# A change to a kernel

A Trainium2 kernel in raw Bass. Each change is traced through the code before it is run; then its result is given, and at the end why.

## The inputs

The reference program's inputs, by name, type and shape:

~~~text
r_user_idx: int32 [2048]
r_context_idx: int32 [2048, 3]
L0_rec_edge_index: int32 [2, 200000]
L0_rec_user_emb: float32 [12500, 64]
L0_rec_service_emb: float32 [12500, 64]
L0_rec_W1: float32 [64, 128]
L0_rec_att_src1: float32 [2, 64]
L0_rec_att_dst1: float32 [2, 64]
L0_rec_b1: float32 [128]
L0_rec_W2: float32 [128, 64]
L0_rec_att_src2: float32 [1, 64]
L0_rec_att_dst2: float32 [1, 64]
L0_rec_b2: float32 [64]
L0_rec_fc_w: float32 [256, 12500]
L0_rec_fc_b: float32 [12500]
~~~

## The kernel

This version passes the check below. Parts that the changes do not touch are left out, as marked.

~~~python
from contextlib import ExitStack, contextmanager
import numpy as np
import concourse.bass as bass
from concourse import mybir
F32 = mybir.dt.float32
F32R = mybir.dt.float32r
I32 = mybir.dt.int32
BF16 = mybir.dt.bfloat16
ALU = mybir.AluOpType
ACT = mybir.ActivationFunctionType
AX = mybir.AxisListType
P = 128
NODES = 12500
EDGES = 200000
D = 64
HEADS1, HEADS2 = 2, 1
BATCH = 2048
CTX = 3
# ... lines 19 to 26 left out
COLS = 2048
# ... lines 28 to 30 left out
IN_PARTS = 125
# ... lines 32 to 37 left out
ROWS = 64
GROUPS = 2 * (-(-(EDGES + NODES) // (P * ROWS * 2)))
TILES = GROUPS * ROWS
CHUNK = 4
# ... lines 42 to 46 left out
GRANULE = 4
# ... lines 48 to 51 left out
PER_TILE = P // GRANULE
SHIFTS = PER_TILE + 2
BATCHES2 = TILES // P
GROUPS2 = TILES // ROWS2
BLOCKS = TILES // P
GRANULES = P * COLS // GRANULE
REG_BATCH = 32
SLOTS = 4
# ... lines 60 to 62 left out
class Mem:
    def __init__(self, nc, stack, stage):
        self.nc, self.stack, self.stage = nc, stack, stage
    def sbuf(self, name, shape, dtype=F32):
        return self.stack.enter_context(self.nc.sbuf_tensor(f"{self.stage}_{name}", shape, dtype))
    def psum(self, name, shape, dtype=F32):
        return self.stack.enter_context(self.nc.psum_tensor(f"{self.stage}_{name}", shape, dtype))
# ... lines 70 to 74 left out
    def did(self, ins):
        ins.then_inc(self.sem, 1)
        self.n += 1
        return self.n
    def settle(self, n=None):
        self.eng.wait_ge(self.sem, self.base + (self.n if n is None else n))
    def then(self, ins):
        self.did(ins)
        self.settle()
def as_float(bits):
    return float(np.array(bits, np.int32).view(np.float32))
def weights_and_sort(nc, dram, keep):
    with ExitStack() as stack:
# ... lines 88 to 99 left out
        nodes = m.sbuf("nodes", [IN_PARTS, per, D])
# ... lines 101 to 132 left out
        ident = keep["ident"]
# ... lines 134 to 167 left out
        def _(sp):
            sp.dma_start(idx[:, :], dram["ctx_idx"].rearrange("(p t) c -> p (t c)", p=P)).then_inc(idx_in, 16)
            sp.dma_start(dst[:, :], dram["edges"][1].rearrange("(p c) -> p c", p=IN_PARTS)).then_inc(edges_in, 16)
            sp.dma_start(src[:, :], dram["edges"][0].rearrange("(p c) -> p c", p=IN_PARTS)).then_inc(edges_in, 16)
# ... lines 172 to 240 left out
        def _(act):
            act.wait_ge(prepared, 2)
            nc.scalar.copy(w1t[:, 0, :], ps_w1t[:, 0:D])
            nc.scalar.copy(w1t[:, 1, :], ps_w1t[:, 0:D]).then_inc(prepared, 1)
            nc.scalar.copy(w2t[:, :], ps_w2t[0:D, 0:P]).then_inc(prepared, 1)
# ... lines 246 to 252 left out
            for n, at in enumerate(range(0, pairs_of, batch)):
# ... lines 254 to 257 left out
                nc.scalar.copy(node_t[:, n % 2, 0:size], turned_nodes[n % 2][:, 0:size]).then_inc(nodes_copied, 1)
# ... lines 259 to 262 left out
            for n in range(1, PART_BITS + 1):
# ... lines 264 to 270 left out
                for h in range(banks // 2):
                    act.wait_ge(after_turn, turned_before + banks + back_order.index(banks // 2 + h) + 1)
                    nc.scalar.copy(upper[:, bank(h)], turned[:, bank(banks // 2 + h)]).then_inc(upper_ready, 1)
        @block.tensor
        def _(pe):
# ... lines 276 to 282 left out
            nc.tensor.transpose(ps_w1t[:, 0:D], w1[:, :], ident[0:D, 0:D]).then_inc(prepared, 1)
            nc.tensor.transpose(ps_w2t[0:D, 0:P], keep["w2ext"][:, 0:D], ident[:, :]).then_inc(prepared, 1)
# ... lines 285 to 292 left out
            nc.tensor.matmul(ps_count[:, 1, 0:1], keep["before"][:, :], asked_until[:, P - 1:P], start=True, stop=True
                             ).then_inc(counted, 1)
# ... lines 295 to 313 left out
            for n in range(PART_BITS):
                for way, order in enumerate((range(banks), back_order)):
                    for i, b in enumerate(order):
                        pe.wait_ge(before_turn, (2 * n + way) * banks + i + 1)
                        for c in range(b * BANK // P, (b + 1) * BANK // P):
# ... lines 319 to 322 left out
                            last = nc.tensor.transpose(out, inp, ident[:, :])
                        last.then_inc(after_turn, 1)
        @block.vector
        def _(dve):
            v = nc.vector
            mine = Steps(dve, step)
            edge_cols = slice(EDGE_AT, COLS)
            bits_a = key_a[0:IN_PARTS, :].bitcast(I32)
            def onehot_lookups():
# ... lines 332 to 342 left out
                look.then(v.tensor_scalar(keep["before"][:, :], keep["lane"][:, :], part_float[:, 0:1], None,
                                          ALU.is_gt))
                for to, of in ((onehot_low, low), (onehot_high, high)):
                    look.did(v.tensor_tensor(to[:, :, :], keep["lane"][:, :].unsqueeze(1).to_broadcast([P, looks, P]),
                                             of[:, :].unsqueeze(2).to_broadcast([P, looks, P]), ALU.is_equal))
# ... lines 348 to 367 left out
            def join_loops(keys):
# ... lines 369 to 372 left out
                mine.then(v.tensor_tensor(keys[0:LOOP_PARTS, LOOP_AT:LOOP_AT + P].bitcast(I32), loop_ids[:, :],
# ... lines 374 to 379 left out
            def compare(to, low, high, lower, upper_part):
                mine.did(v.tensor_tensor(to[lower], low, high, ALU.min))
                return v.tensor_tensor(to[upper_part], low, high, ALU.max)
            def pairs(x, dist):
                return x.rearrange("p (m t d) -> p m t d", t=2, d=dist)
            LOW, HIGH = (slice(None), slice(None), 0, slice(None)), (slice(None), slice(None), 1, slice(None))
            def exchange(to, of, dist):
                a = pairs(of[:, :], dist)
                mine.did(compare(pairs(to[:, :], dist), a[LOW], a[HIGH], LOW, HIGH))
                mine.settle()
            def exchange_then_turn(to, of, dist):
                for b in back_order:
                    a = pairs(of[:, bank(b)], dist)
                    compare(pairs(to[:, bank(b)], dist), a[LOW], a[HIGH], LOW, HIGH).then_inc(before_turn, 1)
            def exchange_turned(to, n, dist):
                for b in range(banks):
                    dve.wait_ge(upper_ready, (n - 1) * (banks + banks // 2) + b + 1)
                    high = upper[:, bank(b, BANK // 2)].rearrange("p (m d) -> p m d", d=dist)
                    mine.did(compare(pairs(to[:, bank(b)], dist), pairs(turned[:, bank(b)], dist)[LOW], high,
                                     LOW, HIGH))
                mine.settle()
            def exchange_turned_back(to, n):
                for h in range(banks // 2):
                    dve.wait_ge(upper_ready, (n - 1) * (banks + banks // 2) + banks + h + 1)
                    dve.wait_ge(after_turn, (2 * n - 1) * banks + back_order.index(h) + 1)
                    mine.did(compare(to, turned[:, bank(h)], upper[:, bank(h)],
                                     (slice(None), bank(h)), (slice(None), bank(banks // 2 + h))))
                mine.settle()
            at, other = key_a, key_b
            for k in range(1, COL_BITS):
                blocks = (COLS - START_OF[k]) >> k
# ... lines 411 to 429 left out
            for k in range(COL_BITS, COL_BITS + PART_BITS + 1):
# ... lines 431 to 434 left out
                else:
# ... lines 436 to 438 left out
                    of = turned
                    for j in reversed(range(n)):
                        to = key_b if (j % 2 == 0) else key_a
                        if of is turned:
                            exchange_turned(to, n, 1 << j)
                        elif j:
                            exchange(to, of, 1 << j)
                        else:
                            exchange_then_turn(to, of, 1 << j)
                        of = to
# ... lines 449 to 451 left out
                for j in reversed(range(COL_BITS)):
                    to = key_a if (at is not key_a) else key_b
                    if at is turned:
                        exchange_turned_back(to, n)
                    else:
                        exchange(to, at, 1 << j)
                    at = to
            assert at is key_a
            dve.sem_inc(sorted_keys, 1)
def index_tiles(nc, dram, keep, m, scratch, ps_free, rows_now, rows_copied):
    parts = [(0, 1), (1, BLOCKS)]
    at = [6 * COLS]
# ... lines 464 to 466 left out
    def tiles_of(x):
        return x.rearrange("p (b e) -> p b e", b=BLOCKS)
    keys = tiles_of(room(BLOCKS * (P + 2)).bitcast(I32))
    node = tiles_of(room(BLOCKS * (P + 2)))
    field, loop, row = (tiles_of(room(BLOCKS * P)) for _ in range(3))
    singles = tiles_of(room(BLOCKS * P).bitcast(I32))
    marks = room(3 * BLOCKS * P // 2).bitcast(BF16).rearrange("p (x b e) -> p x b e", x=3, b=BLOCKS)
# ... lines 474 to 476 left out
    rows_turned = m.sem("rows_turned")
    rows_out = m.sem("rows_out")
    places_out = m.sem("places_out")
# ... lines 480 to 495 left out
    def tensor(pe):
        for n, (lo, hi) in enumerate(parts):
            pe.wait_ge(rows_ready, n + 1)
            for b in range(lo, hi):
# ... lines 500 to 513 stand in the diff
        mine = Steps(dve, step)
        for n, (lo, hi) in enumerate(parts):
            keys_now, node_now, field_now, loop_now, row_now = (x[:, lo:hi, :] for x in (keys, node, field, loop, row))
            starts, ends, others = (marks[:, x, lo:hi, :] for x in range(3))
            own = node_now[:, :, 1:P + 1]
            dve.wait_ge(keys_in[n], 16)
            mine.then(v.tensor_scalar(field_now.bitcast(I32), keys_now[:, :, 1:P + 1], 1, FIELD,
# ... lines 521 to 523 left out
            mine.then(v.tensor_copy(row_now, field_now.bitcast(I32)))
            mine.then(v.tensor_scalar(loop_now, row_now, 0.0, None, ALU.is_equal))
            mine.did(v.tensor_scalar(others, loop_now, -NEG, NEG, ALU.mult, ALU.add))
# ... lines 527 to 529 left out
            mine.did(v.tensor_tensor(loop_now, own, node_now[:, :, 1:2].to_broadcast([P, hi - lo, P]), ALU.subtract))
            dve.wait_ge(step, mine.n - 1)
            for half in range(2):
                of = slice(half * ROWS, half * ROWS + 1)
                mine.did(v.tensor_copy(singles[of, lo:hi, :], row[of, lo:hi, :]))
            mine.did(v.tensor_tensor(starts, own, node_now[:, :, 0:P], ALU.not_equal))
            mine.did(v.tensor_tensor(ends[:, :, ::-1], own, node_now[:, :, 2:P + 2], ALU.not_equal))
            mine.settle()
            mine.did(v.tensor_scalar(starts, starts, NEG, None, ALU.mult))
            mine.did(v.tensor_scalar(ends, ends, NEG, None, ALU.mult))
            mine.settle()
# ... lines 541 to 553 stand in the diff
            "singles_out": singles_out}
def index_asked(nc, dram, keep, m, room, marks_of):
    def words(n, dtype=F32):
        at[0] += n
# ... lines 558 to 560 left out
    more, code = (words(SHIFTS * GRANULE, I32) for _ in range(2))
    codes = words(SHIFTS * GRANULE)
    row_bits, need_bits, count_bits = (words(P, I32) for _ in range(3))
    row, need, until, place, loop = (words(P) for _ in range(5))
    marks = words(3 * P // 2, BF16).rearrange("p (x e) -> p x e", x=3)
    first = words(1)
    turned, turned_first = keep["ps_node"][:, 0:2 * P], keep["ps_node"][0:1, 2 * P:3 * P]
# ... lines 568 to 574 left out
    own = slice(GRANULE, GRANULE + P)
    steps = Steps(None, step)
    def sync(sp, b):
        if b:
            sp.wait_ge(copied, b)
            sp.dma_start(more, bass.AP(tensor=dram["granules"].tensor, offset=b * P * P - GRANULE,
                                       ap=[[P, P], [1, SHIFTS * GRANULE]])).then_inc(more_in, 16)
# ... lines 582 to 586 left out
    def vector(dve, b):
        v = nc.vector
        mine = steps
        mine.eng = dve
# ... lines 591 to 600 left out
        mine.did(v.tensor_copy(row, row_bits))
        mine.settle()
        mine.did(v.tensor_copy(need, need_bits))
        mine.did(v.tensor_copy(until, count_bits))
# ... lines 605 to 608 left out
        mine.did(v.tensor_tensor(first, until[:, 0:1], need[:, 0:1], ALU.subtract))
        mine.did(v.tensor_tensor(loop, marks[:, 0, :], need, ALU.mult))
        mine.settle()
        mine.did(v.scalar_tensor_tensor(out=place, in0=until, scalar=first, in1=need,
                                        op0=ALU.subtract, op1=ALU.mult))
        mine.did(v.tensor_scalar(marks[:, 2, :], loop, -NEG, NEG, ALU.mult, ALU.add))
# ... lines 615 to 619 left out
        tiles = slice(b * P, (b + 1) * P)
        mine.did(v.tensor_copy(keep["rows"][:, tiles], turned[:, 0:P]))
        mine.did(v.tensor_copy(keep["places"][:, tiles], turned[:, P:2 * P]))
        mine.then(v.tensor_copy(keep["window"][0:1, tiles], turned_first))
        dve.sem_inc(copied, 1)
    def tensor(pe, b):
# ... lines 626 to 628 left out
        nc.tensor.transpose(turned[:, 0:P], row, keep["ident"][:, :])
        nc.tensor.transpose(turned[:, P:2 * P], place, keep["ident"][:, :])
        nc.tensor.transpose(turned_first, first, keep["ident"][:, :]).then_inc(turned_all, 1)
# ... lines 632 to 643 left out
def clamp_indices(v, mine, idx, place, below):
    mine.then(v.tensor_copy(place[:, :], idx[:, :]))
    mine.then(v.tensor_scalar(below[:, :], place[:, :], 0.0, float(NODES), ALU.is_lt, ALU.mult))
    mine.then(v.tensor_tensor(place[:, :], place[:, :], below[:, :], ALU.add))
    mine.then(v.tensor_scalar(place[:, :], place[:, :], 0.0, float(NODES - 1), ALU.max, ALU.min))
def choose_granules(nc, dram, keep, m, scratch, ps_free, marked, clear):
    per = COLS // GRANULE
    centre = per // 2
    def wide(n, dtype=F32):
# ... lines 653 to 660 stand in the diff
    above, below = (room[:, n * size:(n + 1) * size].rearrange("p (s t) -> p s t", s=SHIFTS) for n in range(2))
    granule, granules_until = (keep["nodes_now"][:, n, :] for n in range(2))
    spare = keep["nodes_now"][:, 2, :].bitcast(BF16).rearrange("p (t g) -> p t g", t=2)
    centred = m.sbuf("centred", [P, per], BF16)
    late = m.sbuf("late", [1, EARLY])
    chunk_at = m.sbuf("chunk_at", [1, EARLY * CHUNK])
    few = m.sbuf("few", [P, 8])
    few_bits = m.sbuf("few_bits", [P, 4], I32)
    parts = m.sbuf("parts", [P, 4], BF16)
# ... lines 670 to 676 stand in the diff
    all_ids = m.sbuf("all_ids", [P, SHIFTS])
    ps_choose = keep["ps_node"]
    ps_offset, ps_limit, ps_totals = ps_choose[:, 0:1], ps_choose[:, 1:2], ps_choose[:, 2:4]
    ps_parts = ps_choose[:, 8:8 + 4 * SHIFTS].rearrange("p (s c) -> p s c", c=4)
# ... lines 681 to 684 left out
    scanned = m.sem("scanned")
    fields_ready = m.sem("fields_ready")
    converted = m.sem("converted")
# ... lines 688 to 700 left out
    def sync_keys(sp):
        sp.dma_start(keys, dram["keys"][1:1 + P * COLS].rearrange("(p c) -> p c", p=P)).then_inc(keys_in, 16)
# ... lines 703 to 705 left out
    def gpsimd(pool):
        nc.gpsimd.iota(wanted[:, :], [[1, SHIFTS]], base=-1, channel_multiplier=PER_TILE,
                       allow_small_or_imprecise_dtypes=True).then_inc(consts, 1)
    def fetch(pool):
        pool.wait_ge(chosen_ready, 1)
        pool.wait_ge(granules_out, 16)
        for n in range(SHIFTS):
# ... lines 713 to 715 left out
        pool.wait_ge(chosen_in, 16 * SHIFTS)
    def tensor(pe):
        pe.wait_ge(scanned, 1)
        nc.tensor.matmul(ps_offset, keep["before"][:, :], until[:, COLS - 1:COLS], start=True, stop=True)
        nc.tensor.transpose(ps_line, state[:, COLS - 1:COLS], keep["ident"][:, :]).then_inc(turned, 1)
# ... lines 721 to 723 left out
        nc.tensor.matmul(ps_totals[:, 0:1], keep["before"][:, :], granules_until[:, per - 1:per], start=True, stop=True)
# ... lines 725 to 727 left out
        pe.wait_ge(onehots_ready, 1)
        for n in range(SHIFTS):
            t = nc.tensor.matmul(ps_parts[:, n, :], above[:, n, :], parts[:, :], start=True, stop=True)
        t.then_inc(parts_ready, 1)
# ... lines 732 to 750 stand in the diff
        mine = Steps(dve, step)
        dve.wait_ge(keys_in, 16)
        mine.did(v.tensor_scalar(low, keys, (1 << NODE_AT) - 1, None, ALU.bitwise_and))
        mine.did(v.tensor_scalar(edge, keys, 1, FIELD, ALU.logical_shift_right, ALU.bitwise_and))
        mine.did(v.tensor_scalar(node, keys, NODE_AT, FIELD, ALU.logical_shift_right, ALU.bitwise_and))
        mine.settle()
        mine.did(v.tensor_scalar(asks, low, 0.0, None, ALU.is_equal))
        mine.did(v.tensor_scalar(loops, low, 1.0, None, ALU.is_le))
        mine.did(v.tensor_scalar(others, low, 1.0, None, ALU.is_gt))
        mine.settle()
        dve.sem_inc(fields_ready, 1)
        marked(dve)
        mine.did(v.tensor_tensor_scan(state, others, asks, 0.5, ALU.mult, ALU.add))
        mine.did(v.tensor_tensor_scan(until, asks, asks, 0.0, ALU.add, ALU.max))
        mine.settle()
        dve.sem_inc(scanned, 1)
        mine.did(v.memset(line[:, 2, :], 0.0))
        mine.then(v.tensor_copy(late[:, :], keep["window"][:, :].rearrange("o (g r) -> o g r", r=ROWS)[:, LAG:, 0]))
        mine.then(v.scalar_tensor_tensor(out=late[:, :], in0=keep["lane"][0:1, 0:EARLY], scalar=-float(CHUNK * P),
                                         in1=late[:, :], op0=ALU.mult, op1=ALU.add))
        mine.did(v.tensor_scalar(chunk_at[:, :], keep["lane"][0:1, 0:EARLY * CHUNK], -float(P), float(WIDTH - P),
                                 ALU.mult, ALU.add))
        mine.then(v.tensor_scalar(late[:, :], late[:, :], float(CHUNK * P), None, ALU.is_lt))
        mine.then(v.tensor_tensor(chunk_at[:, :].rearrange("o (c b) -> o c b", b=CHUNK),
                                  chunk_at[:, :].rearrange("o (c b) -> o c b", b=CHUNK),
                                  late[:, :].unsqueeze(2).to_broadcast([1, EARLY, CHUNK]), ALU.mult))
        mine.then(v.scalar_tensor_tensor(out=keep["chunk_at"][:, :], in0=keep["lane"][0:1, 0:EARLY * CHUNK],
                                         scalar=float(P), in1=chunk_at[:, :], op0=ALU.mult, op1=ALU.add))
        mine.then(v.tensor_reduce(late[:, 0:1], late[:, :], AX.X, ALU.max))
        mine.then(v.tensor_scalar(late[:, 0:1], late[:, 0:1], float(GRANULES), None, ALU.mult))
        dve.wait_ge(turned, 1)
        mine.did(v.tensor_scalar(line[:, 0, 0:P], ps_line, 0.5, None, ALU.is_equal))
        mine.did(v.tensor_scalar(line[:, 1, 0:P], ps_line, 1.0, None, ALU.is_equal))
        mine.did(v.tensor_scalar(few[:, 0:1], ps_offset, 2.0, None, ALU.mult))
        mine.settle()
# ... lines 786 to 797 stand in the diff
        mine.settle()
        mine.did(v.tensor_scalar(packed, code, NODE_BITS, None, ALU.logical_shift_left))
        mine.then(v.tensor_scalar(granule, granule, few[:, 0:1], None, ALU.subtract))
        mine.did(v.tensor_tensor(packed, packed, row, ALU.bitwise_or))
        mine.did(v.tensor_tensor_scan(granules_until, granule, granule, 0.0, ALU.add, ALU.max))
        mine.settle()
# ... lines 804 to 810 stand in the diff
        mine.did(v.tensor_copy(few_bits[:, 0:1], few[:, 2:3]))
        mine.did(v.memset(parts[:, 3:4], 1.0))
        mine.did(v.tensor_scalar(few[:, 5:6], few[:, 3:4], float(P * PER_TILE), None, ALU.is_gt))
        mine.settle()
        mine.did(v.tensor_scalar(few_bits[:, 1:2], few_bits[:, 0:1], 6, None, ALU.arith_shift_right))
        mine.did(v.tensor_scalar(few_bits[:, 2:3], few_bits[:, 0:1], 63, None, ALU.bitwise_and))
        for n in range(2):
            mine.did(v.tensor_scalar(bounds[:, n, :], keep["lane"][:, 0:SHIFTS], -1.0, few[:, 2 + 2 * n:3 + 2 * n],
                                     ALU.mult, ALU.add))
        mine.settle()
        mine.did(v.tensor_copy(parts[:, 0:2], few_bits[:, 1:3]))
        dve.wait_ge(consts, 1)
        mine.did(v.tensor_scalar(few[:, 6:7], wanted[:, 1:2], 1.0 / PER_TILE, None, ALU.mult))
        mine.settle()
# ... lines 825 to 831 stand in the diff
        dve.sem_inc(onehots_ready, 1)
        dve.wait_ge(parts_ready, 1)
        mine.then(v.scalar_tensor_tensor(out=bounds[:, 1, :], in0=ps_parts[:, :, 0], scalar=64.0, in1=wanted[:, :],
                                         op0=ALU.mult, op1=ALU.subtract))
        mine.then(v.tensor_tensor(bounds[:, 1, :], ps_parts[:, :, 1], bounds[:, 1, :], ALU.add))
        mine.then(v.tensor_scalar(bounds[:, 0, :], bounds[:, 1, :], -1.0, 0.5 - centre, ALU.mult, ALU.add))
        dve.sem_inc(bounds_ready, 1)
        mine.did(v.tensor_copy(valid[:, :], ps_parts[:, :, 3]))
        mine.did(v.tensor_scalar(ids[:, :], ps_parts[:, :, 2], float(per), per / 2 - (GRANULES - 1), ALU.mult, ALU.add))
        mine.did(v.tensor_scalar(all_ids[:, :], wanted[:, :], 0.0, float(GRANULES), ALU.is_lt, ALU.mult))
# ... lines 842 to 845 left out
        last = 7 * COLS + SHIFTS * P
        clear(dve, 0, 7 * COLS)
        clear(dve, last, HEADS1 * WIDTH)
        dve.wait_ge(ranked, SHIFTS)
        clear(dve, 7 * COLS, last)
        mine.then(v.scalar_tensor_tensor(out=ids[:, :], in0=counts[:, :], scalar=0.5, in1=ids[:, :],
                                         op0=ALU.mult, op1=ALU.add))
        mine.then(v.tensor_tensor(ids[:, :], ids[:, :], valid[:, :], ALU.mult))
        mine.then(v.tensor_scalar(ids[:, :], ids[:, :], float(GRANULES - 1), few[:, 7:8], ALU.add, ALU.mult))
        mine.then(v.scalar_tensor_tensor(out=keep["chosen"][:, :], in0=all_ids[:, :], scalar=few[:, 5:6],
                                         in1=ids[:, :], op0=ALU.mult, op1=ALU.add))
        mine.then(v.scalar_tensor_tensor(out=few[:, 6:7], in0=few[:, 3:4], scalar=few[:, 7:8], in1=few[:, 5:6],
                                         op0=ALU.mult, op1=ALU.add))
        size_of = ROWS2 * PER_TILE
        mine.then(v.scalar_tensor_tensor(out=few_bits[:, 3:4], in0=few[:, 5:6], scalar=float(TILES * PER_TILE - 1),
                                         in1=few[:, 6:7], op0=ALU.mult, op1=ALU.add))
        mine.then(v.tensor_scalar(few_bits[:, 3:4], few_bits[:, 3:4], float(size_of - 1), None, ALU.add))
# ... lines 863 to 883 left out
def node_updates(nc, dram, keep, m, acc):
    size = CHUNK * P
    rows_first = m.sbuf("rows_now", [P, CHUNK, ROW2])
    rooms = [(keep["ps_node"], keep["nodes_now"], rows_first)]
# ... lines 888 to 897 left out
    rows_copied = m.sem("rows_copied")
    stored = m.sem("stored")
    def more_room(bank, nodes, rows):
        rooms.append((bank, nodes, rows))
# ... lines 902 to 906 left out
    def den(pe, n, at, b, slot=0, blocks=CHUNK):
        if b == 0 and slot == 0:
            pe.wait_ge(rows_copied, n + 1)
# ... lines 910 to 918 left out
    def rows_of(pe, n, b, slot=0, blocks=CHUNK):
        bank, nodes, _ = rooms[slot]
        if b == 0:
            pe.wait_ge(g_ready, n + 1)
        t = nc.tensor.matmul(bank[:, b * P:b * P + ROW2], nodes[:, 2, b * P:(b + 1) * P], keep["w2ext"][:, :],
# ... lines 924 to 928 left out
    def invert(dve, n, slot=0, blocks=CHUNK):
        bank, nodes, _ = rooms[slot]
        dve.wait_ge(den_ready, n + 1)
        nc.vector.tensor_scalar(nodes[:, 0, 0:blocks * P], bank[:, 0:blocks * P], EPS, None, ALU.add
                                ).then_inc(eps_added, 1)
        dve.wait_ge(eps_added, n + 1)
        nc.vector.reciprocal(nodes[:, 0, 0:blocks * P], nodes[:, 0, 0:blocks * P]).then_inc(inverted, 1)
    def divide(dve, n, slot=0, blocks=CHUNK):
        bank, nodes, _ = rooms[slot]
        dve.wait_ge(inverted, n + 1)
        dve.wait_ge(sums_ready, n + 1)
        nc.vector.tensor_tensor(nodes[:, 0, 0:blocks * P], bank[:, 0:blocks * P], nodes[:, 0, 0:blocks * P], ALU.mult
                                ).then_inc(divided, 1)
    def below(dve, n, slot=0, blocks=CHUNK):
        nodes = rooms[slot][1]
        dve.wait_ge(divided, n + 1)
        nc.vector.tensor_scalar(nodes[:, 1, 0:blocks * P], nodes[:, 0, 0:blocks * P], keep["b1"][:, 0:1], 0.0,
                                ALU.add, ALU.min).then_inc(below_ready, 1)
    def elu(dve, n, slot=0, blocks=CHUNK):
        nodes = rooms[slot][1]
        dve.wait_ge(parts_ready, n + 1)
        nc.vector.scalar_tensor_tensor(out=nodes[:, 2, 0:blocks * P], in0=nodes[:, 1, 0:blocks * P], scalar=-1.0,
                                       in1=nodes[:, 2, 0:blocks * P], op0=ALU.add, op1=ALU.add).then_inc(g_ready, 1)
    def parts(act, n, slot=0, blocks=CHUNK):
        nodes = rooms[slot][1]
        act.wait_ge(below_ready, n + 1)
        nc.scalar.activation(nodes[:, 2, 0:blocks * P], nodes[:, 0, 0:blocks * P], ACT.Relu, bias=keep["b1"][:, 0:1])
        nc.scalar.activation(nodes[:, 1, 0:blocks * P], nodes[:, 1, 0:blocks * P], ACT.Exp).then_inc(parts_ready, 1)
    def copy_rows(act, n, slot=0, blocks=CHUNK):
        bank, _, rows = rooms[slot]
        of = bank[:, :].rearrange("p (b c) -> p b c", b=CHUNK)
# ... lines 960 to 963 left out
        nc.scalar.copy(rows[:, 0:blocks, 0:D], of[:, 0:blocks, 0:D])
        nc.scalar.copy(rows[:, 0:blocks, LOADS:ROW2], of[:, 0:blocks, LOADS:ROW2]).then_inc(rows_copied, 1)
    table = dram["table2"].rearrange("(n b p) c -> p n b c", b=CHUNK, p=P)
    def store(eng, n, c, slot=0):
        eng.wait_ge(rows_copied, n + 2)
        eng.dma_start(table[:, bass.ds(c, 1)].rearrange("p o b c -> p (o b) c"), rooms[slot][2][:, :, :]
                     ).then_inc(stored, 16)
    def first(eng, what):
        if what == "scalar":
            eng.sem_inc(rows_copied, 1)
# ... lines 974 to 979 left out
    both = [(CHUNKS - 2, 0, CHUNK), (CHUNKS - 1, 1, LAST_BLOCKS)]
# ... lines 981 to 1047 left out
    return {"first": first, "more_room": more_room,
            "loop": {"tensor": loop_tensor, "vector": loop_vector, "scalar": loop_scalar},
            "tail": {"tensor": tail_tensor, "vector": tail_vector, "scalar": tail_scalar, "sync": tail_sync},
            "again": {"tensor": again_tensor, "vector": again_vector, "scalar": again_scalar, "sync": again_sync}}
def sum_messages(nc, table, keep, marks, acc, heads, stage, rows, always, meanwhile=None, update=None, general=None,
                 dram_singles=None):
    with ExitStack() as stack:
        m = Mem(nc, stack, stage)
        both = 2 * heads
        width = LOADS + both
        fetched = m.sbuf("fetched", [P, 2 * rows, width])
        rows_now = m.sbuf("rows_now", [P, 2 * rows], I32)
        places_now = m.sbuf("places_now", [P, rows])
        weights_now = m.sbuf("weights_now", [P, heads, rows])
        onehot = m.sbuf("onehot", [P, SLOTS, heads, P])
# ... lines 1063 to 1075 left out
        z = m.sbuf("z", [rows, heads, P])
        weight = z
        old = m.sbuf("old", [1, heads])
        factor = m.sbuf("factor", [1, heads])
# ... lines 1080 to 1086 stand in the diff
                        for c, n in enumerate((both, both, heads, heads))]
        turned_carry = ps_small[0:rows, 4 * rows:4 * rows + 3 * heads]
        ps_factor = ps_small[0:LOADS, 5 * rows:5 * rows + heads]
        landed = [m.sem("landed_even"), m.sem("landed_odd")]
        rows_copied = m.sem("rows_copied")
# ... lines 1092 to 1106 left out
        added = m.sem("added")
        alone = 1 if meanwhile else 0
        if alone:
            single_rows = m.sbuf("single_rows", [1, 2, P], I32)
# ... lines 1111 to 1117 stand in the diff
                    (pairs - 1, pairs, (True, True), True)]
            group_runs = [(0, LAG, False), (LAG, always, True)]
            spare = fetched[:, :, :].rearrange("p r c -> p (r c)")
            size = CHUNK * P
            update["more_room"](ps_sum[0], spare[:, 0:3 * size].rearrange("p (x n) -> p x n", x=3),
                                spare[:, 3 * size:3 * size + CHUNK * ROW2].rearrange("p (b c) -> p b c", b=CHUNK))
# ... lines 1124 to 1148 left out
        def _(pool):
            if meanwhile:
                meanwhile["gpsimd"](pool)
            def two_groups(i, chunks, last=False):
                for half in range(2):
                    wait_alone(pool, summed, (2 * i + half + 1) * rows, pool_passed)
                    wait_alone(pool, rows_copied, 2 * i + half + 1, pool_passed)
                    for r in range(half * rows + alone, (half + 1) * rows):
                        nc.gpsimd.indirect_dma_start(
                            fetched[:, r, :], None, table,
                            bass.IndirectOffsetOnAxis(ap=rows_now[:, r:r + 1], axis=0)).then_inc(landed[half], 16)
            each_run(pool, runs, two_groups)
            if meanwhile:
                meanwhile["fetch"](pool)
# ... lines 1163 to 1167 left out
        def _(sp):
            if meanwhile:
                meanwhile["sync"](sp)
            if update:
                update["first"](sp, "sync")
                sp.wait_ge(meanwhile["singles_out"], 32)
                def two_groups(i):
# ... lines 1175 to 1178 left out
                    for half in range(2):
                        wait_alone(sp, summed, (2 * i + half + 1) * rows, sp_passed)
                        for e in range(0, P, REG_BATCH):
                            _, batch = nc.values_load_multi_w_load_instructions(
                                single_rows[0:1, half, e:e + REG_BATCH], engines=[mybir.EngineType.SP], min_val=0,
                                max_val=NODES, skip_runtime_bounds_check_because="rows are nodes or the one beyond")
# ... lines 1185 to 1193 left out
        def _(pe):
            ident = keep["ident"]
            pe.sem_inc(summed, 2 * rows)
            if meanwhile:
                meanwhile["tensor"](pe)
            def two_groups(i, chunks, last=False):
                for half in range(2):
# ... lines 1201 to 1205 left out
                    tiles = slice(half * rows, (half + 1) * rows)
                    for c in range(both):
                        t = nc.tensor.transpose(ps_scores[:, c, :], fetched[:, tiles, LOADS + c], ident[:, :])
# ... lines 1209 to 1211 left out
                    for to, n in zip(turned_tails, (both, both, heads, heads)):
                        t = nc.tensor.transpose(to, tails[:, c:c + n], ident[0:rows, 0:rows])
# ... lines 1214 to 1216 left out
                    nc.tensor.transpose(turned_carry[:, 0:both], carry[:, 0:rows], ident[0:both, 0:both])
                    nc.tensor.transpose(turned_carry[:, both:3 * heads], carry_back[:, 1:rows + 1],
                                        ident[0:heads, 0:heads]).then_inc(carry_turned, 1)
                    wait_alone(pe, weights_ready, group + 1, pe_passed)
                    for h in range(heads):
                        nc.tensor.transpose(turned_weights[:, h, :], weight[:, h, :], ident[0:rows, 0:rows])
                    nc.tensor.matmul(ps_factor, keep["ones"][0:1, 0:LOADS], factor[:, :], start=True, stop=True
                                     ).then_inc(weights_turned, 1)
                    for r in range(rows):
                        pe.wait_ge(onehot_ready, group * rows + (r + 1))
                        pe.wait_ge(added, group * rows + (r + 1))
                        nc.tensor.matmul(ps_sum[r % SLOTS][0:LOADS, 0:heads * P],
                                         fetched[:, half * rows + r, 0:LOADS],
                                         onehot[:, r % SLOTS].rearrange("p h c -> p (h c)"),
                                         start=True, stop=True).then_inc(summed, 1)
                        if chunks[half]:
                            update["loop"]["tensor"](pe, r, group - LAG, at)
            each_run(pe, runs, two_groups)
            if update:
                pe.wait_ge(added, always * rows + SLOTS)
# ... lines 1237 to 1242 left out
        def _(act):
            if meanwhile:
                meanwhile["scalar"](act)
            else:
                nc.scalar.copy(rows_now[:, :], keep["rows"][:, 0:2 * rows]).then_inc(rows_copied, 2)
            if update:
                update["first"](act, "scalar")
            def two_groups(i, chunks, last=False, skipped=0):
                for half in range(2):
# ... lines 1252 to 1255 left out
                    nc.scalar.copy(places_now[:, :], keep["places"][:, bass.ds((group - skipped) * rows, rows)])
                    if not last:
                        nc.scalar.copy(rows_now[:, half * rows:(half + 1) * rows],
                                       keep["rows"][:, bass.ds((group + 2 - skipped) * rows, rows)]
                                       ).then_inc(rows_copied, 1)
                    act.wait_ge(weights_turned, group + 1)
                    nc.scalar.copy(weights_now[:, :, :], turned_weights).then_inc(weights_copied, 1)
                    if chunks[half]:
                        update["loop"]["scalar"](act, group - LAG)
# ... lines 1265 to 1267 left out
            if general:
                for _ in in_general(act, "scalar"):
                    join(act, 3)
                    nc.scalar.copy(rows_now[:, :], keep["rows"][:, 0:2 * rows]).then_inc(rows_copied, 2)
                    each_run(act, more_runs, lambda i, chunks, last=False: two_groups(i, chunks, last, always))
        @block.vector
        def _(dve):
            v = nc.vector
            if meanwhile:
                meanwhile["vector"](dve)
            v.tensor_copy(lane_close, keep["lane"][:, :]).then_inc(lane_copied, 1)
# ... lines 1279 to 1281 left out
            if not meanwhile:
                v.memset(acc, 0.0).then_inc(added, SLOTS)
            dve.wait_ge(added, SLOTS)
# ... lines 1285 to 1287 left out
            def one_group(group, chunk, marks=marks, skipped=0):
# ... lines 1289 to 1295 left out
                mine.did(v.tensor_tensor(own_loop[:, :, :], ps_scores[:, heads:both, :],
                                         marks[:, 2, at_marks, :].to_broadcast([rows, heads, P]),
# ... lines 1298 to 1354 left out
                def add_run(q):
                    dve.wait_ge(summed, group * rows + (2 * rows + q + 1))
                    dve.wait_ge(added, group * rows + (SLOTS + q))
                    to = acc[:, :, bass.ds(at[q], P)]
                    v.tensor_tensor(to, to, ps_sum[q % SLOTS][0:LOADS, 0:heads * P].rearrange(
                        "p (h c) -> p h c", h=heads), ALU.add).then_inc(added, 1)
# ... lines 1361 to 1386 left out
            if general:
                dve.wait_ge(added, always * rows + SLOTS)
# ... lines 1389 to 1397 left out
def finish_nodes(nc, dram, keep, acc):
    with ExitStack() as stack:
# ... lines 1400 to 1447 left out
        def _(sp):
            nodes = dram["nodes"].rearrange("(n b p) c -> p n b c", b=CHUNK, p=P)
            for i in range(CHUNKS2):
                sp.wait_ge(rows_ready, i + 1)
                sp.dma_start(nodes[:, i], rows[:, i % slots]).then_inc(stored[i % slots], 16)
            for s in range(slots):
                sp.wait_ge(stored[s], 16 * len(range(s, CHUNKS2, slots)))
def dense_layer(nc, dram, keep, out):
    with ExitStack() as stack:
# ... lines 1457 to 1460 left out
        cols = 500
# ... lines 1462 to 1512 left out
        def _(act):
            def load_bias(c, slot):
                act.dma_start(fc_b[:, slot, :], dram["fc_b"].rearrange("(o n) -> o n", o=1)[:, bass.ds(c * span, span)]
                              .to_broadcast([P, span])).then_inc(bias_in[slot], 16)
# ... lines 1517 to 1519 left out
            def high_parts(slot, pieces_now=range(pieces)):
                for s in pieces_now:
                    nc.scalar.copy(w_high[:, slot, :, piece(s)], raw[:, :, piece(s)]).then_inc(w_high_ready, 1)
# ... lines 1523 to 1535 left out
            for t in range(tiles):
# ... lines 1537 to 1540 left out
                nc.scalar.copy(x_high[:, :, t * P:(t + 1) * P], turned[t % 2][:, 0:deep]).then_inc(x_high_ready, 1)
# ... lines 1542 to 1584 left out
        def _(pool):
            pool.wait_ge(idx_ready, 1)
            for t in range(tiles):
                if t >= 2:
                    pool.wait_ge(x_turned, t - 1)
                for c in range(parts):
                    row = keep["ranks"][:, t * CTX + c - 1:t * CTX + c] if c else idx[:, t:t + 1]
                    nc.gpsimd.indirect_dma_start(
                        gathered[:, t % 2, c * D:(c + 1) * D], None, dram["nodes"] if c else dram["user"],
                        bass.IndirectOffsetOnAxis(ap=row, axis=0)).then_inc(landed[t % 2], 16)
# ... lines 1595 to 1655 left out
def program(nc, dram):
    with ExitStack() as stack:
        m = Mem(nc, stack, "all")
        keep = {
            "ident": m.sbuf("ident", [P, P]), "lane": m.sbuf("lane", [P, P]), "ones": m.sbuf("ones", [P, P]),
            "before": m.sbuf("before", [P, P]),
            "w1z": m.sbuf("w1z", [LOADS, HEADS1, P]), "den_of": m.sbuf("den_of", [LOADS, HEADS1, P]),
            "w2ext": m.sbuf("w2ext", [P, ROW2]), "b1": m.sbuf("b1", [P, 1]), "b2": m.sbuf("b2", [P, D]),
            "ranks": m.sbuf("ranks", [P, ASKED // P], I32),
        }
        with ExitStack() as graph:
# ... lines 1667 to 1686 left out
            def meanwhile(inner, ps_free, rows_now, rows_copied, added):
                def clear(dve, lo, hi):
                    nc.vector.memset(flat[0:LOADS, lo:hi], 0.0).then_inc(added, 2 if lo == 0 else 1)
                index = index_tiles(nc, dram, keep, inner, flat, ps_free, rows_now, rows_copied)
                choose = choose_granules(nc, dram, keep, inner, flat, ps_free, index["marked"], clear)
                def sync(sp):
                    index["sync"](sp)
                    choose["sync_keys"](sp)
                    index["sync_marks"](sp)
                def tensor(pe):
                    index["tensor"](pe)
                    choose["tensor"](pe)
                def scalar(act):
                    index["scalar"](act)
                    choose["scalar"](act)
                def vector(dve):
                    index["vector"](dve)
                    choose["vector"](dve)
                return {"sync": sync, "gpsimd": choose["gpsimd"], "fetch": choose["fetch"], "tensor": tensor,
                        "scalar": scalar, "vector": vector, "singles_out": index["singles_out"]}
            sum_messages(nc, dram["table1"], keep, keep["marks"], acc, HEADS1, "layer1", ROWS, GROUPS,
                         meanwhile=meanwhile, update=update, dram_singles=dram["singles"])
# ... lines 1709 to 1729 left out
~~~

## The check

Each version is built for the chip and then run in the instruction-level simulator with its race detector on. The run must end, and the outputs must be finite and agree with the reference within bounds. A version can fail by a data race, a semaphore race, a deadlock, NaN or inf, wrong values, a read of memory that it has not written, or a refusal by the build. The simulator fills memory that was never written with NaN and refuses most reads of bytes that still belong to an earlier tile. The race detector takes semaphore waits and drains, with what follows from them, as order. Queue order serves between TensorE's matmuls and transposes, except in the row-tile case below; on another engine it does not order a compute instruction's write after an earlier compute instruction's read, whatever the distance. It also counts as data races, when nothing orders them, two engines on one PSUM bank and 32-partition quadrant, reads included; two matmuls from different row tiles of one tiling mode into one bank and quadrant; and two Pool instructions in which different Q7 cores both read or both write the same 16 partitions, the cores being counted from each operand's start partition. A wait on an engine's compute instruction covers its earlier compute instructions. Most reads of SBUF or PSUM bytes last written under another tensor's name are refused, padding included.

## Change 1, to the kernel above

~~~diff
--- before.py
+++ after.py
@@ -500,14 +500,14 @@
                 if b >= 2:
                     pe.wait_ge(rows_out, b - 1)
                     pe.wait_ge(places_out, b - 1)
-                to = ps_free[b % 2]
+                to = ps_free[:, b % 2, :]
                 nc.tensor.transpose(to[:, 0:P], row[:, b, :], keep["ident"][:, :])
                 nc.tensor.transpose(to[0:1, P:2 * P], node[:, b, 1:2], keep["ident"][:, :])
-                nc.tensor.transpose(ps_free[2 + b % 2][:, 0:P], loop[:, b, :], keep["ident"][:, :]).then_inc(rows_turned, 1)
+                nc.tensor.transpose(ps_free[:, 2 + b % 2, 0:P], loop[:, b, :], keep["ident"][:, :]).then_inc(rows_turned, 1)
     def scalar(act):
         for b in range(BLOCKS):
             act.wait_ge(rows_turned, b + 1)
-            nc.scalar.copy(keep["places"][:, b * P:(b + 1) * P], ps_free[2 + b % 2][:, 0:P]).then_inc(places_out, 1)
+            nc.scalar.copy(keep["places"][:, b * P:(b + 1) * P], ps_free[:, 2 + b % 2, 0:P]).then_inc(places_out, 1)
         act.wait_ge(places_out, BLOCKS)
     def vector(dve):
         v = nc.vector
@@ -541,13 +541,14 @@
             dve.sem_inc(rows_ready, 1)
             for b in range(lo, hi):
                 dve.wait_ge(rows_turned, b + 1)
-                of, cols = ps_free[b % 2], slice(b * P, (b + 1) * P)
+                of, cols = ps_free[:, b % 2, :], slice(b * P, (b + 1) * P)
                 if b == 0:
                     v.tensor_copy(rows_now[:, :], of[:, 0:P]).then_inc(rows_copied, 2)
                 else:
                     v.tensor_copy(keep["rows"][:, cols], of[:, 0:P])
                 v.tensor_copy(keep["window"][0:1, cols], of[0:1, P:2 * P]).then_inc(rows_out, 1)
         dve.wait_ge(rows_out, BLOCKS)
+        dve.wait_ge(places_out, BLOCKS)
     def marked(eng):
         eng.wait_ge(marks_in, 16 * 6)
     return {"sync": sync, "sync_marks": sync_marks, "tensor": tensor, "scalar": scalar, "vector": vector, "marked": marked,
@@ -653,8 +654,10 @@
         x = scratch[:, n * COLS:(n + 1) * COLS]
         return x if dtype is F32 else x.bitcast(dtype)
     keys, low, edge, node = (wide(n, I32) for n in range(4))
-    edges, nodes, asks, loops, others, state = (wide(n) for n in range(4, 10))
-    until, need, own_row, row = wide(10), wide(11), wide(0), wide(4, I32)
+    in_psum = ps_free[:, :, :].rearrange("p s c -> p (s c)")
+    asks = nodes = need = in_psum
+    edges, loops, others, state = wide(4), wide(7), wide(8), wide(9)
+    until, own_row, row = wide(10), wide(11), wide(0, I32)
     code, packed = wide(5, I32), wide(6, I32)
     room = scratch[:, 7 * COLS:12 * COLS].bitcast(BF16)
     size = SHIFTS * P
@@ -670,7 +673,7 @@
     line = m.sbuf("line", [1, 4, P + 1])
     wanted = m.sbuf("wanted", [P, SHIFTS])
     bounds = m.sbuf("bounds", [P, 2, SHIFTS])
-    lane_wide = m.sbuf("lane_wide", [P, P])
+    lane_wide = keep["ps_node"][:, 384:384 + P]
     counts = m.sbuf("counts", [P, SHIFTS])
     valid = m.sbuf("valid", [P, SHIFTS])
     ids = m.sbuf("ids", [P, SHIFTS])
@@ -732,19 +735,21 @@
         for n in range(SHIFTS):
             if n >= SLOTS:
                 pe.wait_ge(ranked, n - SLOTS + 1)
-            nc.tensor.matmul(ps_free[n % SLOTS][:, :], above[:, n, :], centred[:, :], start=True, stop=True
+            nc.tensor.matmul(ps_free[:, n % SLOTS, :], above[:, n, :], centred[:, :], start=True, stop=True
                              ).then_inc(spread, 1)
     def scalar(act):
         act.wait_ge(fields_ready, 1)
-        nc.scalar.copy(nodes, node).then_inc(converted, 1)
         nc.scalar.copy(edges, edge).then_inc(converted, 1)
+        act.wait_ge(scanned, 1)
+        for s in range(SLOTS):
+            nc.scalar.copy(ps_free[:, s, :], node[:, s * 512:(s + 1) * 512]).then_inc(converted, 1)
         store_packed(act)
         act.wait_ge(bounds_ready, 1)
         for n in range(SHIFTS):
             act.wait_ge(spread, n + 1)
             if n >= 2:
                 act.wait_ge(ranked, n - 1)
-            nc.scalar.activation(spare[:, n % 2, :], ps_free[n % SLOTS][:, :], ACT.Sign, bias=bounds[:, 0, n:n + 1], scale=-1.0,
+            nc.scalar.activation(spare[:, n % 2, :], ps_free[:, n % SLOTS, :], ACT.Sign, bias=bounds[:, 0, n:n + 1], scale=-1.0,
                                  accum_out=counts[:, n:n + 1]).then_inc(ranked, 1)
     def vector(dve):
         v = nc.vector
@@ -786,12 +791,11 @@
         mine.then(v.tensor_tensor_scan(line[:, 2, 1:P + 1], line[:, 0, 0:P], line[:, 1, 0:P], 0.0, ALU.mult, ALU.add))
         mine.then(v.tensor_scalar(line[:, 3, 0:P], line[:, 2, 0:P], -0.5, 1.0, ALU.mult, ALU.add))
         dve.sem_inc(limited, 1)
-        dve.wait_ge(converted, 2)
-        mine.then(v.scalar_tensor_tensor(out=own_row, in0=nodes, scalar=1.0, in1=loops, op0=ALU.add, op1=ALU.mult))
-        mine.then(v.scalar_tensor_tensor(out=own_row, in0=edges, scalar=-1.0, in1=own_row, op0=ALU.add, op1=ALU.add))
+        dve.wait_ge(converted, 1 + SLOTS)
+        mine.then(v.scalar_tensor_tensor(out=nodes, in0=nodes, scalar=1.0, in1=loops, op0=ALU.add, op1=ALU.mult))
         dve.wait_ge(turned, 2)
         mine.did(v.tensor_copy(few[:, 1:2], ps_limit))
-        mine.then(v.tensor_copy(row, own_row))
+        mine.then(v.scalar_tensor_tensor(out=row, in0=edges, scalar=-1.0, in1=nodes, op0=ALU.add, op1=ALU.add))
         mine.then(v.tensor_scalar(need, state, few[:, 1:2], few[:, 0:1], ALU.is_ge, ALU.add))
         mine.did(v.scalar_tensor_tensor(out=code, in0=until, scalar=2.0, in1=need, op0=ALU.mult, op1=ALU.add))
         mine.did(v.tensor_reduce(granule, need.rearrange("p (g e) -> p g e", e=GRANULE), AX.X, ALU.max))
@@ -804,7 +808,7 @@
         dve.sem_inc(packed_ready, 1)
         dve.sem_inc(counted, 1)
         mine.did(v.tensor_scalar(centred[:, :], granules_until, -float(centre), None, ALU.add))
-        mine.did(v.tensor_scalar(lane_wide[:, :], keep["lane"][:, :], float(PER_TILE), None, ALU.mult))
+        mine.did(v.tensor_scalar(lane_wide, keep["lane"][:, :], float(PER_TILE), None, ALU.mult))
         dve.wait_ge(totals_ready, 1)
         mine.then(v.tensor_copy(few[:, 2:4], ps_totals))
         mine.did(v.tensor_tensor(few[:, 4:5], few[:, 2:3], granules_until[:, per - 1:per], ALU.add))
@@ -825,7 +829,7 @@
         mine.did(v.tensor_copy(parts[:, 2:3], few[:, 6:7]))
         for n, to in enumerate((above, below)):
             mine.did(v.scalar_tensor_tensor(
-                out=to, in0=lane_wide[:, :].unsqueeze(1).to_broadcast([P, SHIFTS, P]), scalar=-1.0,
+                out=to, in0=lane_wide.unsqueeze(1).to_broadcast([P, SHIFTS, P]), scalar=-1.0,
                 in1=bounds[:, n, :].unsqueeze(2).to_broadcast([P, SHIFTS, P]), op0=ALU.add, op1=ALU.is_ge))
         mine.settle()
         mine.then(v.tensor_tensor(above, above, below, ALU.subtract))
@@ -1080,7 +1084,8 @@
         ps_scores = m.psum("ps_scores", [rows, both, P])
         ps_small = m.psum("ps_small", [P, 512])
         ps_weights = m.psum("ps_weights", [P, 512])
-        ps_sum = [m.psum(f"ps_sum{s}", [P, 512]) for s in range(SLOTS)]
+        ps_sums = m.psum("ps_sums", [P, SLOTS, 512])
+        ps_sum = [ps_sums[:, s, :] for s in range(SLOTS)]
         lane_close = ps_weights[:, 256:256 + P]
         turned_weights = ps_weights[:, 0:heads * rows].rearrange("p (h r) -> p h r", h=heads)
         turned_tails = [ps_small[0:n, c * rows:(c + 1) * rows]
@@ -1111,7 +1116,7 @@
             list_in = m.sem("list_in")
             single_landed = [m.sem("single_landed_even"), m.sem("single_landed_odd")]
             sp_passed = m.sem("sp_passed")
-        meanwhile = meanwhile(m, ps_sum, rows_now, rows_copied, added) if meanwhile else {}
+        meanwhile = meanwhile(m, ps_sums, rows_now, rows_copied, added) if meanwhile else {}
         pairs = always // 2
         if update:
             runs = [(0, 1, (False, False)), (1, 2, (False, True)), (2, pairs - 1, (True, True)),
~~~

### Trace

1. Hunks in order.
   - `index_tiles` tensor, scalar and vector: `ps_free[b % 2]` becomes `ps_free[:, b % 2, :]`, and DVE gains `dve.wait_ge(places_out, BLOCKS)`.
   - `choose_granules` names: `asks = nodes = need = in_psum`, a [128, 2048] fp32 view of four PSUM banks. `row` moves from `wide(4)` to `wide(0)`, and `own_row` moves to `wide(11)`.
   - `lane_wide` moves from its own SBUF tensor to `keep["ps_node"][:, 384:512]`.
   - PE spread matmuls: indexing only.
   - ACT: `edges` is copied first. After `scanned`, four copies of `node` go into the banks, each with `converted` +1.
   - DVE: waits for `converted` 1 + SLOTS, computes `nodes` in place, and writes `row` directly from the last sum.
   - The uses of `lane_wide` follow its new shape.
   - `sum_messages`: four PSUM tensors become one `ps_sums` [P, 4, 512], and `meanwhile` receives it.

2. Shapes and space of `ps_sums`. 4 * 512 fp32 = 8192 bytes per partition, the same four banks as four [P, 512] tensors. `ps_sum[s]` is `ps_sums[:, s, :]`, 2 KiB at a multiple of 2 KiB within the tensor. `ps_sum[r % SLOTS][0:LOADS, 0:heads * P]` still indexes a 2-D view. A matmul output of 512 columns fits one bank. This closes on shape. SBUF shrinks by 512 bytes per partition for `lane_wide`, so no space question arises.

3. Does the first write of `asks` meet index traffic in the same banks? With BLOCKS blocks, PE writes slots 0/1 for `to` and 2/3 for `loop`. ACT reads slots 2/3 and increments `places_out`; DVE reads slots 0/1 and increments `rows_out`. Before the choose part begins, DVE waits for `rows_out` BLOCKS and now for `places_out` BLOCKS. The ACT copies waited for `rows_turned`, so they also cover the PE writes. The added wait closes the question for both engines.

4. Width and legality of the DVE writes. `v.tensor_scalar(asks, low, 0.0, None, ALU.is_equal)` writes fp32, a 4-byte dtype, into PSUM, which is allowed. It spans 2048 columns over contiguous banks in one partition. The Trainium skill states that trn2 can read several banks in one instruction; for a VectorE write it measures an access stepping into the next bank. Width alone shows no fault.

5. Inputs of the two scans. `tensor_tensor_scan(state, others, asks, ...)` has `others` in `wide(8)`, SBUF, and `asks` in PSUM: one PSUM tensor input. The next line is `mine.did(v.tensor_tensor_scan(until, asks, asks, 0.0, ALU.add, ALU.max))`. Here both tensor inputs are `in_psum`. Does the second count when it names the same bytes? The Trainium skill's PSUM page allows a VectorE instruction at most one tensor input from PSUM, and says that the chip reads a second one as zeros without reporting an error. Its exceptions are pointer scalars and the match-load pairs; a scan is neither. The operand is outside the hardware rule.

6. Would the rule change values? The recurrence is max(asks + state, asks). With asks in {0, 1} and state from 0.0, the sum is never below asks. If the second input were zeros, max(asks + state, 0) would be the same number. For asks 1, 0, 1 both give 1, 1, 2. A wrong value is therefore not what this line produces; the illegality of the operand is what remains.

7. The other new PSUM operands. `nodes` in place: in0 PSUM, in1 `loops` SBUF. `row`: in0 `edges` SBUF, in1 `nodes` PSUM. `code`: `until` SBUF, `need` PSUM. The reduce over `need` has one input. `above`/`below`: `lane_wide` PSUM, `bounds` SBUF. Each has one, so the `until` scan is the only breach. Elsewhere the kernel pairs `turned` in PSUM with `upper`, copied out by ACT, in keeping with the rule.

8. ACT's copies into the four banks. ACT waits for `scanned` 1, which DVE increments after `mine.settle()` over both scans, so `asks` is dead. `converted` runs 1 for `edges`, then 2, 3, 4, 5. DVE waits for 1 + 4 = 5 before reading `nodes`. Between `scanned` and that wait, DVE's printed work touches `line`, `late`, `chunk_at`, `few`, `ps_line` and `ps_offset`, not these banks. No cycle: `scanned` precedes the wait. Closed.

9. Reuse of bytes. `row` in `wide(0)` covers `keys`, last read by the three field extractions and settled. `edges` in `wide(4)` is no longer overwritten by `row`, so there is no overlap within that instruction. `node` in `wide(3)` is read late by ACT, but the clear of columns 0 to 7 * COLS follows the wait for `converted` 5. `need` overwrites `nodes` after `mine.then` on `row`. PE's spread matmuls come after `onehots_ready`, which DVE raises after its settled reads of `need`. Closed.

10. `lane_wide` in the `ps_node` bank. Columns 384 to 511 share the 2 KiB bank with `ps_totals` at columns 2 to 3. DVE runs `dve.sem_inc(counted, 1)`, the `centred` write, the `lane_wide` write, and only then `dve.wait_ge(totals_ready, 1)`. PE issues `nc.tensor.matmul(ps_totals[:, 0:1], ..., granules_until[:, per - 1:per], ...)`. Its wait is among left-out lines, but its operand is ready at `counted`, and DVE prints no increment between the `lane_wide` write and its wait for the result. The pair appears unordered: TensorE write and VectorE write, same bank, all quadrants. That is a bank conflict if the kernel reaches simulation.

11. Is `lane_wide` safe later? The `ps_parts` matmuls wait for `onehots_ready`, after DVE's reads settled, and write columns 8 to 143. A `start=True` clears bits, not data. Only step 10's pair stands.

12. Weighing. Two faults are found. The `until` scan takes two PSUM tensor inputs, an operand combination that the hardware rule forbids on every schedule and that is visible while the instruction is built. The `ps_node` bank conflict is found only by the race detector, in the run. The skill speaks of the chip's silence and names no build message, so some doubt remains as to which stage stops it. Met in order, the operand comes first: the forecast is a refusal by the build, with the bank conflict as the alternative if the scan is accepted.

Verdict before the run: the build refuses it (chance of passing: 5 in 100).

### Result

The version was refused by the build.

~~~text
AssertionError: tensor_tensor_scan: data0 and data1 cannot both be in PSUM
  line 1278, in sum_messages: @block.vector
  line 1282, in _: meanwhile["vector"](dve)
  line 1709, in vector: choose["vector"](dve)
  line 769, in vector: mine.did(v.tensor_tensor_scan(until, asks, asks, 0.0, ALU.add, ALU.max))
~~~

## Trying a fix

Step 5 found it: the message's data0 and data1 at line 769 are both `asks`, one PSUM view. One needs an SBUF copy; `wide(6)` is idle until `packed`. Step 10's unordered `lane_wide` write is mended too, by placing it after `totals_ready`.

~~~diff
--- before.py
+++ after.py
@@ -657,4 +657,5 @@
     in_psum = ps_free[:, :, :].rearrange("p s c -> p (s c)")
     asks = nodes = need = in_psum
+    asks_copy = wide(6)
     edges, loops, others, state = wide(4), wide(7), wide(8), wide(9)
     until, own_row, row = wide(10), wide(11), wide(0, I32)
@@ -761,4 +762,5 @@
         mine.settle()
         mine.did(v.tensor_scalar(asks, low, 0.0, None, ALU.is_equal))
+        mine.did(v.tensor_scalar(asks_copy, low, 0.0, None, ALU.is_equal))
         mine.did(v.tensor_scalar(loops, low, 1.0, None, ALU.is_le))
         mine.did(v.tensor_scalar(others, low, 1.0, None, ALU.is_gt))
@@ -767,5 +769,5 @@
         marked(dve)
         mine.did(v.tensor_tensor_scan(state, others, asks, 0.5, ALU.mult, ALU.add))
-        mine.did(v.tensor_tensor_scan(until, asks, asks, 0.0, ALU.add, ALU.max))
+        mine.did(v.tensor_tensor_scan(until, asks, asks_copy, 0.0, ALU.add, ALU.max))
         mine.settle()
         dve.sem_inc(scanned, 1)
@@ -809,6 +811,6 @@
         dve.sem_inc(counted, 1)
         mine.did(v.tensor_scalar(centred[:, :], granules_until, -float(centre), None, ALU.add))
+        dve.wait_ge(totals_ready, 1)
         mine.did(v.tensor_scalar(lane_wide, keep["lane"][:, :], float(PER_TILE), None, ALU.mult))
-        dve.wait_ge(totals_ready, 1)
         mine.then(v.tensor_copy(few[:, 2:4], ps_totals))
         mine.did(v.tensor_tensor(few[:, 4:5], few[:, 2:3], granules_until[:, per - 1:per], ALU.add))
~~~

The scan now has one PSUM and one SBUF input with equal values. The copy is settled before the scan, which is settled before `packed` reuses its bytes, and it takes no new space. The added step is counted by `mine`. After `totals_ready`, TensorE likely leaves the `ps_node` bank alone until `onehots_ready`. Left-out uses of columns 384 to 511 or of `ps_free` remain the main doubt, so a pass is likely but not certain. Chance of passing: 82 in 100.

The patched version passed the check.

The run confirms that the scan accepts `asks` with an SBUF copy; it was a simulator run, not one on a chip. The patch cures the fault; its copy stands in `wide(6)`, the room that `asks` had before the change. "Idle" holds within `choose_granules` only: the index views begin at `at = [6 * COLS]`. Calling the `lane_wide` write unordered rests on left-out waits, and its move was not tested alone.

## Why change 1 failed

The deciding rule is the builder's: the two data operands of a scan may not both lie in PSUM. The Trainium skill's PSUM page agrees, allowing a VectorE instruction at most one tensor input from there. Before the change `asks` was `wide(6)`, a slice of the SBUF scratch, and that placement protected the scan.

On a chip. The build refuses this version, so no program exists and nothing reaches a chip.

The trace in hindsight. The forecast was right, and step 5 decided it. The result settles the doubt in step 12 about which stage stops the kernel: the builder does.

Step 10's bank conflict was never reached by a run. It rested partly on left-out PE lines, as the step says, and no message names it. In the patched version `dve.wait_ge(totals_ready, 1)` stands before the `lane_wide` write, so the pass neither proves nor refutes the conflict. By the printed order it remains likely.

To carry over. When a change moves a VectorE operand from SBUF to PSUM under an existing name, list every instruction that reads that name and check that no more than one tensor input is then in PSUM, counting the same tensor given twice as two.
